# Layer norm, cross-attention and a top-two mixture-of-experts with residual

A Trainium2 kernel in raw Bass, and a series of changes to it. Each change is traced through the code, then its result is given.

For each of four batches the kernel normalises the rows, projects them, attends over the text context and adds the residual, then normalises again and routes every row to two of eight experts. Each row is split into two float16 halves in `send` and scattered by Pool's indirect DMAs into the DRAM buffer `rows`, grouped by expert. The sync queue loads 24 tiles of those rows with `load_rows`; the tensor engine runs `firsts` and `seconds`, the scalar engine `gelu`, the vector engine `split`, `gate` and `result`, and Pool adds the outputs into `out` with `scatter`. The two `proj` banks are shared by all projections in the order of `projection_order`, counted by `proj_full` and `proj_free`. Every cross-engine order is an explicit semaphore count, with each DMA adding 16.

## The inputs

The reference program's inputs, by name, type and shape:

~~~text
x: float32 [4, 512, 256]
ctx_768: float32 [4, 512, 192]
L0_xattn_Wq: float32 [256, 256]
L0_xattn_bq: float32 [256]
L0_xattn_Wk: float32 [192, 256]
L0_xattn_bk: float32 [256]
L0_xattn_Wv: float32 [192, 256]
L0_xattn_bv: float32 [256]
L0_ffn_Wr: float32 [8, 256]
L0_ffn_W1: float32 [8, 1024, 256]
L0_ffn_b1: float32 [8, 1024]
L0_ffn_W2: float32 [8, 256, 1024]
L0_ffn_b2: float32 [8, 256]
~~~

## The kernel

This version passes the check below. Parts that the changes do not touch are left out, as marked.

~~~python
import math
from contextlib import ExitStack
import concourse.bass as bass
from concourse import mybir
F32 = mybir.dt.float32
F16 = mybir.dt.float16
BF16 = mybir.dt.bfloat16
I32 = mybir.dt.int32
ALU = mybir.AluOpType
ACT = mybir.ActivationFunctionType
AX = mybir.AxisListType
P = 128
B, LQ, D = 4, 512, 256
LK, TXT = 512, 192
E, M = 8, 1024
EPS = 1e-5
LEAST = -3e38
SCALE = float(D) ** -0.5
QT = LQ // P
KT = LK // P
NT = B * QT
DC = D // P
MC = M // P
TXT2 = TXT - P
FEAT = TXT + 1
PART = [P, FEAT - P]
N = NT * P
META = 4
ROW = D + META
TR = 2 * P
REGION = TR + N
UNITS = 2 * E
RING = 4
STAGE = list(range(RING + 1)) + [(u - RING - 1) % RING for u in range(RING + 1, UNITS)]
XBUF = 3
WARM2 = 5
WARM3 = 6
MQ = MC // 4
FIRST_E = E - 1
MINI = -(-((B - 2) * LQ - FIRST_E * (P - 1)) // P)
EARLY = -(-(2 * (B - 1) * LQ - MINI * P - E * (TR - 1)) // TR)
BLOCKS = (2 * N - MINI * P - EARLY * TR + E * (P - 1)) // P
SINGLES = E - 1
PAIRS = (BLOCKS - SINGLES) // 2
LATE = PAIRS + SINGLES
SLOTS = EARLY + LATE + MINI
FIRST_LATE = MINI + EARLY
SEG = 2 * E
XB = 2
MB = 4
WARM = 14
def expert_tiles():
    pairs = list(range(EARLY + PAIRS))
    singles = list(range(EARLY + PAIRS, EARLY + LATE))
    alone = EARLY + PAIRS - SINGLES - 1
    first = list(range(EARLY + LATE, SLOTS))
    return first + pairs[:alone] + [s for both in zip(pairs[alone:-1], singles) for s in both] + pairs[-1:]
TILES = expert_tiles()
NTILES = len(TILES)
LAST = NTILES - 1
def is_pair(t):
    return TILES[t] < EARLY + PAIRS
def halves(t):
    return 2 if is_pair(t) else 1
def width(t):
    return P * halves(t)
def chunks(t):
    return MQ * 2 // halves(t)
def groups(t):
    return MC // chunks(t)
BEFORE = [sum(halves(k) for k in range(t)) for t in range(NTILES + 1)]
GROUPS = [sum(groups(k) for k in range(t)) for t in range(NTILES + 1)]
def projection_order():
    def steps(name, b, count):
        return [(name, b, k) for k in range(count)]
    order = steps("a", 0, DC) + steps("qb", 0, 1)
    b = 0
    order += steps("v", 0, KT)[0:1] + steps("xt", 0, 2) + steps("v", 0, KT)[1:3] + steps("q", 0, 2)
    order += steps("v", 0, KT)[3:4] + steps("sum", 0, 1) + steps("xt", b + 1, 2) + steps("q", b + 1, 2)
    order += steps("sum", 1, 1) + steps("v", b + 1, KT)[0:2] + steps("v", b + 1, KT)[2:4]
    for b in range(1, B - 1):
        order += steps("x2t", b - 1, 2) + steps("sum", 2 * b, 1) + steps("logits", b - 1, 1) + steps("xt", b + 1, 2)
        order += steps("q", b + 1, 2) + steps("rank", b - 1, 1) + steps("sum", 2 * b + 1, 1) + steps("v", b + 1, KT)[0:2]
# ... lines 84 to 88 left out
def taken_by_vector(use):
    return use[0] in ("rank", "sum", "qb") or use[0:2] == ("v", 0)
def build(nc, x, ctxT, WqT, bq, WkT, WvB, WrT, W1T, b1, W2T, b2, rows, out):
    uses = projection_order()
    with ExitStack() as ctx:
        def psum(name, shape, dt=F32):
            return ctx.enter_context(nc.psum_tensor(name, shape, dt))
        def sem(name):
            return ctx.enter_context(nc.semaphore(name))
        def sb(name, shape, dt=F32, scope=ctx):
            return scope.enter_context(nc.sbuf_tensor(name, shape, dt))
# ... lines 100 to 172 left out
        def sa(name, shape, dt=F32):
            return sb(name, shape, dt, attn)
# ... lines 175 to 196 left out
        def sm(name, shape, dt=F32):
            return sb(name, shape, dt, moe)
# ... lines 199 to 249 left out
        pads_set = sem("pads_set")
        chosen_ready = sem("chosen_ready")
        gate_ready = sem("gate_ready")
        sent = [sem(f"sent{i}") for i in range(2)]
        staged_in = [sem(f"staged_in{i}") for i in range(RING + 1)]
        squared = sem("squared")
        scale_ready = sem("scale_ready")
# ... lines 257 to 275 left out
        def bank_of(*use):
            return proj[uses[use] % 2]
        def unit_tiles(u):
            e = u // 2
            return (w1h[:, e, :], w1l[:, e, :]) if u % 2 == 0 else (w2h[:, e, :], w2l[:, e, :])
        def rows_in(t):
            return 16 * (t // XB + 1)
        def metas_in(t):
            return 16 * (t // MB + 1)
        def split_of(t, m):
            return GROUPS[t] + m // chunks(t) + 1
        block = ctx.enter_context(nc.Block())
        @block.sync
        def _(sp):
# ... lines 290 to 323 left out
            for u in range(5, UNITS):
# ... lines 325 to 329 left out
                if u == 10:
                    load_ctx(3)
            def load_rows(t):
                if t >= XB:
                    sp.wait_ge(h_full, GROUPS[t - XB + 1])
                if t >= MB:
                    sp.wait_ge(added, 16 * BEFORE[t - MB + 1])
                slot, wide = TILES[t], width(t)
                first = sp.value_load(row_of[0:1, slot:slot + 1], min_val=0, max_val=E * REGION - wide)
                sp.dma_start_transpose(xT[:, t % XB, :, 0:wide],
                                       rows[bass.ds(first, wide), 0:D].bitcast(F16)).then_inc(xt_in[t % XB], 16)
                sp.dma_start(xm[:, t % MB, 0:halves(t), :],
                             rows[bass.ds(first, wide), D:ROW].rearrange("(h p) d -> p h d", p=P)).then_inc(meta_in[t % MB], 16)
            sp.wait_ge(tables_ready, 1)
            sp.wait_ge(pads_set, 16 * E)
            for i in range(2):
                sp.wait_ge(sent[i], 16 * QT * 2)
            sp.wait_ge(s_full, QT * B)
            load_rows(0)
            load_rows(1)
            sp.wait_ge(low_ready, UNITS - 1)
            sp.dma_start(b2_sb[:], b2.partition_broadcast(P)).then_inc(b2_in, 16)
            sp.wait_ge(tables_ready, 2)
            sp.wait_ge(sent[0], 16 * QT * 4)
            for t in range(MINI, FIRST_LATE):
                load_rows(t)
            sp.wait_ge(tables_ready, 3)
            for i in range(2):
                sp.wait_ge(sent[i], 16 * QT * 4)
            for t in range(FIRST_LATE, NTILES):
                load_rows(t)
            sp.wait_ge(spare_set, 16)
# ... lines 362 to 364 left out
        def _(pool):
            nc.gpsimd.memset(busy[:], 1.0).then_inc(busy_set, 1)
            nc.gpsimd.memset(ident[:], 0.0).then_inc(prep, 1)
            nc.gpsimd.memset(ones[:], 1.0).then_inc(prep, 1)
            nc.gpsimd.memset(send[0][:], 0.0).then_inc(prep, 1)
            nc.gpsimd.memset(ones32[:], 1.0)
            nc.gpsimd.memset(half[:], -0.5)
# ... lines 372 to 397 left out
            nc.gpsimd.iota(base[:], pattern=[[REGION, E]], base=TR, channel_multiplier=0, **exact).then_inc(consts, 1)
            pool.wait_ge(consts, 1)
            def rsqrt(which, b, var, done):
                pool.wait_ge(var, b + 1)
                nc.gpsimd.tensor_tensor(rstd[:, which, b * QT:(b + 1) * QT], vare[:, which, b * QT:(b + 1) * QT],
                                        half[:, b * QT:(b + 1) * QT], ALU.pow).then_inc(done, 1)
            def second_over_first(b):
                pool.wait_ge(gap_ready, b + 1)
                nc.gpsimd.tensor_tensor(ratio[:], euler[:], gap[:], ALU.pow).then_inc(ratio_ready, 1)
            def send_rows(b, k, tiles=range(QT)):
                pool.wait_ge(gate_ready, b + 1)
                pool.wait_ge(row_split, 2 * (b + 1))
                for q in tiles:
                    pool.indirect_dma_start(out=rows, out_offset=bass.IndirectOffsetOnAxis(ap=place[:, b, k, q:q + 1], axis=0),
                                            in_=send[b % 2][:, q, :], in_offset=None).then_inc(sent[b % 2], 16)
            rsqrt(0, 0, ln_var, ln_rstd)
            for b in range(B):
                last = b == B - 1
                if not last:
                    rsqrt(0, b + 1, ln_var, ln_rstd)
                if not b:
                    pool.wait_ge(prep, 5)
                    for e in range(E):
                        pool.dma_start(rows[e * REGION:e * REGION + TR, :].rearrange("(h p) d -> p h d", p=P),
                                       send[0][:, 0:2, :]).then_inc(pads_set, 16)
                    pool.dma_start(out[N:N + TR, :].rearrange("(h p) d -> p h d", p=P),
                                   send[0][:, 0:2, 0:D]).then_inc(spare_set, 16)
                if b:
                    second_over_first(b - 1)
                    send_rows(b - 1, 0)
                if not last:
                    rsqrt(1, b, ln2_var, ln2_rstd)
                if b:
                    send_rows(b - 1, 1)
            rsqrt(1, B - 1, ln2_var, ln2_rstd)
            def scatter(t):
                for r in range(halves(t)):
                    pool.wait_ge(y_ready, BEFORE[t] + r + 1)
                    if r == 0:
                        pool.wait_ge(added, 16 * (BEFORE[t] + r))
                    pool.indirect_dma_start(out=out, out_offset=bass.IndirectOffsetOnAxis(
                                                ap=xm[:, t % MB, r, META - 1:META].bitcast(I32), axis=0),
                                            in_=y2[:, t % 2, r, :], in_offset=None, compute_op=ALU.add).then_inc(added, 16)
            second_over_first(B - 1)
            pool.wait_ge(stored, 16 * (B - 1))
            pool.wait_ge(spare_set, 16)
            scatter(0)
            send_rows(B - 1, 0)
            send_rows(B - 1, 1)
            for t in range(1, FIRST_LATE):
                scatter(t)
            pool.wait_ge(stored, 16 * B)
            for t in range(FIRST_LATE, NTILES):
                scatter(t)
        @block.tensor
        def _(pe):
# ... lines 454 to 456 left out
            def begin(use):
# ... lines 458 to 460 left out
                return proj[n % 2]
            def taken(use):
                pe.wait_ge(proj_free[uses[use] % 2], uses[use] // 2 + 1)
            def fold():
# ... lines 465 to 511 left out
            def scores(b, q):
# ... lines 513 to 521 left out
                i.then_inc(s_full, 1)
            def turn_probs(b, q):
                n = QT * b + q
                pe.wait_ge(p_ready, n + 1)
# ... lines 526 to 530 left out
            def attend(b, q):
                n = QT * b + q
                pe.wait_ge(pt_ready, n + 1)
                if n >= 2:
                    pe.wait_ge(x2_ready, n - 1)
                for k in range(KT):
                    i = nc.tensor.matmul(o_ps[n % 2][:, 0:D], probsT[:, n % 2, k, :], v_sb[:, k, :],
                                         start=(k == 0), stop=(k == KT - 1))
                i.then_inc(o_full, 1)
            def turn_normal(b):
                pe.wait_ge(xn2_ready, b + 1)
                turn_rows("x2t", b, xn2)
            def logits(b):
                pe.wait_ge(wr_in, 16)
                bank = begin(("logits", b, 0))
# ... lines 546 to 551 left out
                i.then_inc(proj_full, 1)
            def ranks(b):
                bank = begin(("rank", b, 0))
                pe.wait_ge(chosen_ready, b + 1)
                m = chosen[:].rearrange("p q e -> p (q e)")
                n = QT * E
                nc.tensor.matmul(bank[:, 0:n], before[:], m, start=True, stop=False, skip_group_check=True)
                for k in range(1, QT):
                    nc.tensor.matmul(bank[:, k * E:n], ones[:], m[:, 0:n - k * E], start=False, stop=False,
                                     skip_group_check=True)
                for k in range(QT):
                    i = nc.tensor.matmul(bank[:, n:n + E], ones[:], m[:, k * E:(k + 1) * E], start=False,
                                         stop=(k == QT - 1), skip_group_check=True)
                i.then_inc(proj_full, 1)
            def add_all(e):
# ... lines 567 to 572 left out
                nc.tensor.matmul(bank[:, 0:2], ones32[:], sq[:, 2 * e:2 * e + 2, 0],
                                 start=True, stop=True).then_inc(proj_full, 1)
            def keep_warm(n, bank=o_ps[0]):
                for k in range(n):
                    nc.tensor.matmul(bank[:], busy[:, 0:P], busy[:], start=True, stop=True)
# ... lines 578 to 586 left out
            scores(b, 1)
            scores(b, 2)
            turn_probs(b, 0)
            scores(b, 3)
            turn_probs(b, 1)
            attend(b, 0)
            attend(b, 1)
            turn_x(b + 1)
            turn_probs(b, 2)
            turn_probs(b, 3)
            queries(b + 1)
            add_all(1)
            attend(b, 2)
            attend(b, 3)
            values(b + 1, range(0, 2))
            values(b + 1, range(2, 4))
            for b in range(1, B - 1):
# ... lines 604 to 607 left out
                add_all(2 * b)
                scores(b, 2)
                logits(b - 1)
                attend(b, 0)
                turn_probs(b, 1)
                turn_probs(b, 2)
                scores(b, 3)
                turn_x(b + 1)
                attend(b, 1)
                queries(b + 1)
                turn_probs(b, 3)
                attend(b, 2)
                ranks(b - 1)
                add_all(2 * b + 1)
                attend(b, 3)
                values(b + 1, range(0, 2))
# ... lines 624 to 655 left out
            def expert(t):
                slot = TILES[t]
                if t == 0:
                    pe.wait_ge(tables_ready, 1)
                if t == MINI:
                    pe.wait_ge(tables_ready, 2)
                return pe.value_load(expert_of[0:1, slot:slot + 1], min_val=0, max_val=E - 1)
            def firsts(t, e, s):
                if t == 0:
                    pe.wait_ge(low_ready, 2 * FIRST_E - 1)
                if t == MINI:
                    pe.wait_ge(low_ready, UNITS - 1)
                for piece in range(2 * s * chunks(t), 2 * (s + 1) * chunks(t)):
                    hidden(t, e, piece)
            def seconds(t, e, r, s):
                if t == 0:
                    pe.wait_ge(low_ready, 2 * FIRST_E)
                if t == MINI:
                    pe.wait_ge(low_ready, UNITS)
                for m in range(s * chunks(t), (s + 1) * chunks(t)):
                    second(t, e, r, m)
            b = B - 1
            scores(b, 0)
            scores(b, 1)
            turn_normal(b - 1)
            add_all(2 * b)
            scores(b, 2)
            turn_probs(b, 0)
            logits(b - 1)
            turn_probs(b, 1)
            scores(b, 3)
            attend(b, 0)
            turn_probs(b, 2)
            attend(b, 1)
            ranks(b - 1)
            add_all(2 * b + 1)
            turn_probs(b, 3)
            attend(b, 2)
            attend(b, 3)
            e0 = expert(0)
            firsts(0, e0, 0)
            firsts(0, e0, 1)
            e1 = expert(1)
            firsts(1, e1, 0)
            seconds(0, e0, 0, 0)
            firsts(1, e1, 1)
            seconds(0, e0, 0, 1)
            turn_normal(b)
            seconds(1, e1, 0, 0)
            seconds(1, e1, 0, 1)
            e2 = expert(2)
            logits(b)
            firsts(2, e2, 0)
            firsts(2, e2, 1)
            firsts(2, e2, 2)
            firsts(2, e2, 3)
            ranks(b)
            now = e2
            for t in range(MINI, LAST - 1):
                if t + 1 == FIRST_LATE:
                    pe.wait_ge(tables_ready, 3)
                then = expert(t + 1)
                for s in range(groups(t + 1)):
                    firsts(t + 1, then, s)
                for r in range(halves(t)):
                    for s in range(groups(t)):
                        seconds(t, now, r, s)
                now = then
            then = expert(LAST)
            firsts(LAST, then, 0)
            firsts(LAST, then, 1)
            for s in range(groups(LAST - 1)):
                seconds(LAST - 1, now, 0, s)
            firsts(LAST, then, 2)
            firsts(LAST, then, 3)
            for k in range(2):
                for r in range(2):
                    seconds(LAST, then, r, 2 * k)
                    seconds(LAST, then, r, 2 * k + 1)
        @block.scalar
        def _(act):
            act.dma_start(bq_sb[:], bq).then_inc(b_in, 16)
            act.dma_start(b1_sb[:], b1).then_inc(b_in, 16)
            def take(use, out_ap, in_ap, bias=None, scale=1.0):
                n = uses[use]
                if taken_by_vector(use):
# ... lines 742 to 745 left out
                else:
                    nc.scalar.activation(out_ap, in_ap, ACT.Identity, bias=bias, scale=scale).then_inc(proj_free[n % 2], 1)
            def soft(b, q):
                n = QT * b + q
                act.wait_ge(max_ready, n + 1)
                if n >= 2:
                    act.wait_ge(t_full, n - 1)
                nc.scalar.activation(probs[:, n % 2, :], s_ps[n % 2][:, 0:LK], ACT.Exp, bias=negmax[:, n:n + 1],
                                     accum_out=rowsum[:, n:n + 1]).then_inc(p_ready, 1)
            def take_turned(b, q):
                n = QT * b + q
                act.wait_ge(t_full, n + 1)
# ... lines 758 to 776 left out
            def folded():
                for c in range(DC):
                    take(("a", 0, c), a_sb[:, c, 0:FEAT], bank_of("a", 0, c)[:, 0:FEAT])
            def value(b, k):
                take(("v", b, k), v_sb[:, k, :], bank_of("v", b, k)[:, 0:D])
# ... lines 782 to 786 left out
            def turned_rows(name, b):
                for c in range(DC):
                    take((name, b, c), normT[:, c, :], bank_of(name, b, c)[:])
# ... lines 790 to 795 left out
            def take_logits(b):
                take(("logits", b, 0), lg[:].rearrange("p a b -> p (a b)"), bank_of("logits", b, 0)[:, 0:QT * E])
# ... lines 798 to 814 left out
            turned_rows("xt", b + 1)
            high(1)
            take_turned(b, 2)
            query(b + 1, 0)
            take_turned(b, 3)
            query(b + 1, 1)
            high(u + 2)
            square(u + 4)
            value(b + 1, 0)
            value(b + 1, 1)
            store(b)
            high(u + 3)
            value(b + 1, 2)
            square(u + 5)
            value(b + 1, 3)
            for b in range(1, B - 1):
                u = QT * b
                soft(b, 0)
                turned_rows("x2t", b - 1)
                take_turned(b, 0)
                soft(b, 1)
                take_logits(b - 1)
                soft(b, 2)
                high(u)
                take_turned(b, 1)
                square(u + 2)
                turned_rows("xt", b + 1)
                take_turned(b, 2)
                high(u + 1)
                soft(b, 3)
                query(b + 1, 0)
                square(u + 3)
                query(b + 1, 1)
                take_turned(b, 3)
                square(u + 4)
                high(u + 2)
                value(b + 1, 0)
                value(b + 1, 1)
                value(b + 1, 2)
                high(u + 3)
                square(u + 5)
                store(b)
                value(b + 1, 3)
            def load_gelu():
                nc.scalar.activation(warm[:, 1:2], warm[:, 0:1], ACT.Gelu).then_inc(warmed, 1)
            def expert(t):
                slot = TILES[t]
                if t == 0:
                    act.wait_ge(down_ready, 1)
                    act.wait_ge(tables_ready, 1)
                if t == MINI:
                    act.wait_ge(tables_ready, 2)
                return act.value_load(expert_of[0:1, slot:slot + 1], min_val=0, max_val=E - 1)
            def gelu(t, s, e):
# ... lines 869 to 880 left out
            b = B - 1
            u = QT * b
            soft(b, 0)
            turned_rows("x2t", b - 1)
            soft(b, 1)
            square(u + 2)
            take_turned(b, 0)
            take_logits(b - 1)
            soft(b, 2)
            take_turned(b, 1)
            high(u)
            soft(b, 3)
            square(u + 3)
            take_turned(b, 2)
            take_turned(b, 3)
            high(u + 1)
            load_gelu()
            high(u + 2)
            high(u + 3)
            e1 = expert(1)
            e0 = expert(0)
            gelu(0, 0, e0)
            gelu(0, 1, e0)
            gelu(1, 0, e1)
            store(b)
            gelu(1, 1, e1)
            turned_rows("x2t", b)
            take_logits(b)
            for t in range(MINI, NTILES):
                if t == FIRST_LATE:
                    act.wait_ge(tables_ready, 3)
                e = expert(t)
                for s in range(groups(t)):
                    gelu(t, s, e)
        @block.vector
        def _(dve):
# ... lines 917 to 922 left out
            def after(name):
                dve.wait_ge(chain, at[name])
# ... lines 925 to 965 left out
            def ln1_apply(b, q):
                if q == 0:
                    dve.wait_ge(ln_rstd, b + 1)
                    if b:
                        dve.wait_ge(proj_full, uses["xt", b - 1, 1] + 1)
                i = normal(0, b, q, xn[:, q, :], x_sb[b % XBUF][:, q, :])
                if q == QT - 1:
                    i.then_inc(xn_ready, 1)
            def ln2_apply(b):
                dve.wait_ge(ln2_rstd, b + 1)
                if b:
                    dve.wait_ge(proj_full, uses["x2t", b - 1, 1] + 1)
                    dve.wait_ge(row_split, 2 * b)
                for q in range(QT):
                    i = normal(1, b, q, xn2[:, q, :], x_sb[b % XBUF][:, q, :])
                i.then_inc(xn2_ready, 1)
            def halves_of(b):
                return (send[b % 2][:, :, k * (D // 2):(k + 1) * (D // 2)].bitcast(F16) for k in range(2))
            def rows_high(b):
                dve.wait_ge(xn2_ready, b + 1)
                if b >= 2:
                    dve.wait_ge(sent[b % 2], 32 * QT * (b // 2))
                if b == 0:
                    dve.wait_ge(pads_set, 16 * E)
                    dve.wait_ge(spare_set, 16)
                high, rest = halves_of(b)
                nc.vector.tensor_copy(high, xn2[:]).then_inc(row_split, 1)
            def rows_low(b):
                dve.wait_ge(row_split, 2 * b + 1)
                high, rest = halves_of(b)
                nc.vector.tensor_tensor(rest, xn2[:], high, ALU.subtract).then_inc(row_split, 1)
            def row_max(b, q):
                n = QT * b + q
                dve.wait_ge(s_full, n + 1)
                nc.vector.tensor_reduce(negmax[:, n:n + 1], s_ps[n % 2][:, 0:LK], AX.X, ALU.max,
                                        negate=True).then_inc(max_ready, 1)
            def invert(b, q):
                n = QT * b + q
                dve.wait_ge(p_ready, n + 1)
                nc.vector.reciprocal(rowinv[:, n:n + 1], rowsum[:, n:n + 1]).then_inc(inv_ready, 1)
            def residual(b, q):
                n = QT * b + q
                dve.wait_ge(inv_ready, n + 1)
# ... lines 1009 to 1037 left out
            def scales_down():
                after("power")
                nc.vector.tensor_scalar(down[:], power[:], 2.0 ** 23, 49 * 2.0 ** 23, ALU.mult, ALU.add).then_inc(down_ready, 1)
# ... lines 1041 to 1052 left out
            def wide(a):
                return a.unsqueeze(2).to_broadcast([P, QT, E])
            first_one, second_one = picks[:, 0], picks[:, 1]
            def extra(b):
                return send[b % 2][:, :, D:ROW]
# ... lines 1058 to 1061 left out
            def route_less(b):
                after("top")
                mark("less_top", nc.vector.tensor_tensor(less_top[:], lg[:], wide(top[:]), ALU.subtract))
# ... lines 1065 to 1068 left out
            def route_first8(b):
                after("first_at")
                mark("first8", nc.vector.tensor_reduce(extra(b)[:, :, 2], first_at[:], AX.X, ALU.max))
            def route_first_one(b):
                after("first8")
                mark("first_one", nc.vector.tensor_tensor(first_one, rank8[:], wide(extra(b)[:, :, 2]), ALU.is_equal))
# ... lines 1075 to 1078 left out
            def route_gap(b):
                after("others")
                nc.vector.tensor_reduce(gap[:], others[:], AX.X, ALU.max).then_inc(gap_ready, 1)
            def route_second_at(b):
                dve.wait_ge(gap_ready, b + 1)
                mark("second_at", nc.vector.tensor_tensor(second_at[:], others[:], wide(gap[:]), ALU.is_equal))
            def route_second_rank(b):
                after("second_at")
                mark("second_rank", nc.vector.tensor_tensor(second_rank[:], second_at[:], rank8[:], ALU.mult))
            def route_second8(b):
                after("second_rank")
                mark("second8", nc.vector.tensor_reduce(second8[:], second_rank[:], AX.X, ALU.max))
            def route_second_one(b):
                after("second8")
                mark("second_one", nc.vector.tensor_tensor(second_one, rank8[:], wide(second8[:]), ALU.is_equal))
            def route_chosen(b):
                after("second_one")
                nc.vector.tensor_tensor(chosen[:], first_one, second_one, ALU.add).then_inc(chosen_ready, 1)
# ... lines 1097 to 1109 left out
            def gate_sum(b):
                nc.vector.tensor_copy(extra(b)[:, :, 3].bitcast(I32), token[:, QT * b:QT * (b + 1)])
                dve.wait_ge(ratio_ready, b + 1)
                mark("exp_sum", nc.vector.tensor_scalar(exp_sum[:], ratio[:], 1.0, None, ALU.add))
            def gate_first(b):
                after("exp_sum")
                mark("gate_first", nc.vector.reciprocal(extra(b)[:, :, 0], exp_sum[:]))
            def gate_second(b):
                after("gate_first")
                nc.vector.tensor_tensor(extra(b)[:, :, 1], ratio[:], extra(b)[:, :, 0], ALU.mult)
            def place_next(b):
                n = uses["rank", b, 0]
                bank = proj[n % 2]
                dve.wait_ge(proj_full, n + 1)
                ahead = nextrow[:, b, :].unsqueeze(1).to_broadcast([P, QT, E])
                mark("next_at", nc.vector.tensor_tensor(next_at[:], bank[:, 0:QT * E].rearrange("p (q e) -> p q e", e=E),
                                                        ahead, ALU.add))
                nc.vector.tensor_tensor(nextrow[:, b + 1, :], bank[:, QT * E:QT * E + E], nextrow[:, b, :],
                                        ALU.add).then_inc(proj_free[n % 2], 1)
            def place_picks(b):
                after("next_at")
                nc.vector.tensor_tensor(place_of[:, 0], next_at[:], first_one, ALU.mult)
                mark("place_of", nc.vector.tensor_tensor(place_of[:, 1], next_at[:], second_one, ALU.mult))
            def place_sums(b):
                after("place_of")
                nc.vector.tensor_reduce(place[:, b, :, :], place_of[:], AX.X, ALU.max).then_inc(gate_ready, 1)
            def per_slot(a, n, k):
                return a.unsqueeze(2).to_broadcast([P, n, k])
            def per_part(a, n, k):
                return a.unsqueeze(1).to_broadcast([P, n, k])
            first = slice(0, FIRST_E)
            first_slots = slice(EARLY + LATE, SLOTS)
            def counted(b):
                n = uses["rank", b, 0]
                dve.wait_ge(proj_free[n % 2], n // 2 + 1)
# ... lines 1145 to 1151 left out
            def first_float():
                after("whole")
                mark("whole_f", nc.vector.tensor_copy(whole_f[:, first], whole[:, first]))
# ... lines 1155 to 1255 left out
            def late_rows():
# ... lines 1257 to 1271 left out
                nc.vector.tensor_tensor(again[:, EARLY:EARLY + LATE], late_offset[:], late_start[:], ALU.subtract)
                nc.vector.tensor_copy(row_of[:, EARLY:EARLY + LATE], late_start[:]).then_inc(tables_ready, 1)
            def ln1_moments(b):
                for q in range(QT):
                    ln1_moment(b, q)
# ... lines 1277 to 1283 left out
            b = 0
            u = 0
            ln1_moments(0)
            ln1_applied(0)
            query_bias()
            first_value(0)
            first_value(1)
            first_value(2)
            set_out()
            first_value(3)
            row_max(0, 0)
            scale_bounds(0)
            scale_power(0)
            scale_up(0)
            invert(0, 0)
            row_max(0, 1)
            row_max(0, 2)
            ln1_moments(1)
            row_max(0, 3)
            low(0, 0)
            ln1_applied(1)
            residual(0, 0)
            invert(0, 1)
            low(0, 1)
            low(1, 0)
            scale_bounds(1)
            scale_power(1)
            scale_up(1)
            ln2_moment(0, 0)
            residual(0, 1)
            invert(0, 2)
            ln2_moment(0, 1)
            residual(0, 2)
            low(1, 1)
            ln2_moment(0, 2)
            invert(0, 3)
            residual(0, 3)
            low(2, 0)
            ln2_moment(0, 3)
            aggregate(1, 0)
            add_eps(1, 0)
            low(2, 1)
            ln2_apply(0)
            for b in range(1, B - 1):
                u = QT * b
                row_max(b, 0)
                ln1_moment(b + 1, 0)
                ln1_moment(b + 1, 1)
                low(u - 1, 0)
                rows_high(b - 1)
                scale_bounds(2 * b)
                ln1_moment(b + 1, 2)
                row_max(b, 1)
                ln1_moment(b + 1, 3)
                invert(b, 0)
                row_max(b, 2)
                scale_power(2 * b)
                aggregate(0, b + 1)
                add_eps(0, b + 1)
                route_top(b - 1)
                scale_up(2 * b)
                low(u - 1, 1)
                rows_low(b - 1)
                ln1_apply(b + 1, 0)
                ln1_apply(b + 1, 1)
                ln1_apply(b + 1, 2)
                ln1_apply(b + 1, 3)
                route_less(b - 1)
                low(u, 0)
                route_first_at(b - 1)
                row_max(b, 3)
                low(u, 1)
                residual(b, 0)
                route_first8(b - 1)
                route_first_one(b - 1)
                route_others(b - 1)
                invert(b, 1)
                invert(b, 2)
                ln2_moment(b, 0)
                route_gap(b - 1)
                route_second_at(b - 1)
                residual(b, 1)
                route_second_rank(b - 1)
                route_second8(b - 1)
                low(u + 1, 0)
                route_second_one(b - 1)
                route_chosen(b - 1)
                gate_sum(b - 1)
                low(u + 1, 1)
                ln2_moment(b, 1)
                gate_first(b - 1)
                place_next(b - 1)
                scale_bounds(2 * b + 1)
                gate_second(b - 1)
                place_picks(b - 1)
                invert(b, 3)
                place_sums(b - 1)
                scale_power(2 * b + 1)
                scale_up(2 * b + 1)
                residual(b, 2)
                residual(b, 3)
                ln2_moment(b, 2)
                ln2_moment(b, 3)
                low(u + 2, 0)
                aggregate(1, b)
                add_eps(1, b)
                low(u + 2, 1)
                ln2_apply(b)
            def split(t, s, e):
                if t == 0:
                    dve.wait_ge(low_ready, 2 * FIRST_E)
                dve.wait_ge(g_ready, GROUPS[t] + s + 1)
                m, n = slice(s * chunks(t), (s + 1) * chunks(t)), slice(0, width(t))
                by = up[:, bass.ds(e * 2, 1), 1:2].rearrange("p a n -> p (a n)").bitcast(F32)
                nc.vector.tensor_scalar(gh[:, t % 2, m, n], g[:, m, n], by, None, ALU.mult).then_inc(g_high, 1)
                dve.wait_ge(g_high, GROUPS[t] + s + 1)
                nc.vector.scalar_tensor_tensor(out=gl[:, t % 2, m, n], in0=g[:, m, n], scalar=by, in1=gh[:, t % 2, m, n],
                                               op0=ALU.mult, op1=ALU.subtract).then_inc(gs_ready, 1)
            def gate(t):
                dve.wait_ge(meta_in[t % MB], metas_in(t))
                slot, n = TILES[t], slice(0, halves(t))
                rank = rank_of[:, slot:slot + 1]
                first, second, choice = (xm[:, t % MB, n, c] for c in range(3))
                nc.vector.scalar_tensor_tensor(out=gates[:, 0, n], in0=choice, scalar=rank, in1=first,
                                               op0=ALU.is_equal, op1=ALU.mult)
                link(nc.vector.scalar_tensor_tensor(out=gates[:, 1, n], in0=choice, scalar=rank, in1=second,
                                                    op0=ALU.not_equal, op1=ALU.mult))
                link(nc.vector.tensor_tensor(gates[:, 2, n], gates[:, 0, n], gates[:, 1, n], ALU.add))
                nc.vector.scalar_tensor_tensor(out=gates[:, 3, n], in0=lane[:, n], scalar=again[:, slot:slot + 1],
                                               in1=gates[:, 2, n], op0=ALU.is_ge, op1=ALU.mult).then_inc(gated, 1)
            def result(t, r, e):
                if t == 0:
                    dve.wait_ge(b2_in, 16)
                    dve.wait_ge(down_ready, 2)
                    dve.wait_ge(low_ready, UNITS)
                if t >= 2 and r == 0:
                    dve.wait_ge(added, 16 * BEFORE[t - 1])
                if r == 0:
                    dve.wait_ge(gated, t + 1)
                dve.wait_ge(y_full, BEFORE[t] + r + 1)
                nc.vector.scalar_tensor_tensor(out=y1[:, r, :], in0=y_ps[(BEFORE[t] + r) % 2][:, 0:D], scalar=undo[:, bass.ds(e, 1)],
                                               in1=b2_sb[:, bass.ds(e, 1), :].rearrange("p a n -> p (a n)"),
                                               op0=ALU.mult, op1=ALU.add).then_inc(y_biased, 1)
                dve.wait_ge(y_biased, BEFORE[t] + r + 1)
                nc.vector.tensor_scalar(y2[:, t % 2, r, :], y1[:, r, :], gates[:, 3, r:r + 1], None,
                                        ALU.mult).then_inc(y_ready, 1)
            def expert(t):
                slot = TILES[t]
                if t == 0:
                    dve.wait_ge(tables_ready, 1)
                if t == MINI:
                    dve.wait_ge(tables_ready, 2)
                return dve.value_load(expert_of[0:1, slot:slot + 1], min_val=0, max_val=E - 1)
            b = B - 1
            u = QT * b
            row_max(b, 0)
            first_have()
            row_max(b, 1)
            first_units()
            low(u - 1, 0)
            low(u - 1, 1)
            first_float()
            scale_bounds(2 * b)
            first_scan()
            first_begin()
            rows_high(b - 1)
            first_expert()
            row_max(b, 2)
            scale_power(2 * b)
            route_top(b - 1)
            first_hot()
            route_less(b - 1)
            scale_up(2 * b)
            first_rows()
            route_first_at(b - 1)
            rows_low(b - 1)
            route_first8(b - 1)
            row_max(b, 3)
            route_first_one(b - 1)
            first_at_row()
            route_others(b - 1)
            route_gap(b - 1)
            route_second_at(b - 1)
            first_done()
            invert(b, 0)
            invert(b, 1)
            route_second_rank(b - 1)
            residual(b, 0)
            route_second8(b - 1)
            invert(b, 2)
            route_second_one(b - 1)
            ln2_moment(b, 0)
            route_chosen(b - 1)
            gate_sum(b - 1)
            low(u, 0)
            gate_first(b - 1)
            place_next(b - 1)
            gate_second(b - 1)
            place_picks(b - 1)
            scale_bounds(2 * b + 1)
            place_sums(b - 1)
            scale_power(2 * b + 1)
            invert(b, 3)
            residual(b, 1)
            scale_up(2 * b + 1)
            early_have()
            early_units()
            ln2_moment(b, 1)
            early_float()
            low(u, 1)
            scales_down()
            early_scan()
            scales_undo()
            residual(b, 2)
            early_begin()
            ln2_moment(b, 2)
            early_experts()
            residual(b, 3)
            early_hots()
            low(u + 1, 0)
            ln2_moment(b, 3)
            early_rows()
            aggregate(1, b)
            early_ats()
            e0 = expert(0)
            low(u + 1, 1)
            add_eps(1, b)
            low(u + 2, 0)
            split(0, 0, e0)
            split(0, 1, e0)
            e1 = expert(1)
            early_done()
            ln2_apply(b)
            low(u + 2, 1)
            split(1, 0, e1)
            split(1, 1, e1)
            rows_high(b)
            low(u + 3, 0)
            low(u + 3, 1)
            gate(0)
            route_top(b)
            rows_low(b)
            route_less(b)
            result(0, 0, e0)
            route_first_at(b)
            route_first8(b)
            route_first_one(b)
            route_others(b)
            route_gap(b)
            e2 = expert(2)
            route_second_at(b)
            route_second_rank(b)
            route_second8(b)
            route_second_one(b)
            split(2, 0, e2)
            route_chosen(b)
            split(2, 1, e2)
            gate_sum(b)
            split(2, 2, e2)
            place_next(b)
            gate_first(b)
            place_picks(b)
            gate_second(b)
            place_sums(b)
            gate(1)
            result(1, 0, e1)
            split(2, 3, e2)
            before, now = e1, e2
            for t in range(MINI, LAST - 1):
                if t > MINI:
                    result(t - 1, halves(t - 1) - 1, before)
                if t + 1 == FIRST_LATE:
                    dve.wait_ge(tables_ready, 3)
                then = expert(t + 1)
                for s in range(groups(t + 1)):
# ... lines 1559 to 1568 left out
            then = expert(LAST)
            split(LAST, 0, then)
            split(LAST, 1, then)
            gate(LAST - 1)
            result(LAST - 1, 0, now)
            split(LAST, 2, then)
            split(LAST, 3, then)
            gate(LAST)
            result(LAST, 0, then)
            result(LAST, 1, then)
def kernel(x, ctx_768, L0_xattn_Wq, L0_xattn_bq, L0_xattn_Wk, L0_xattn_bk, L0_xattn_Wv, L0_xattn_bv,
# ... lines 1580 to 1583 left out
    def lay(a, *axes):
        a = np.asarray(a)
        return np.ascontiguousarray(a.transpose(*axes) if axes else a)
# ... lines 1587 to 1600 left out
    args = [nc.dram_tensor(n, a.shape, mybir.dt.from_np(a.dtype), kind="ExternalInput").ap() for n, a in arrays.items()]
    out = nc.dram_tensor("out", (N + TR, D), F32, kind="ExternalOutput").ap()
    rows = nc.dram_tensor("rows", (E * REGION, ROW), F32).ap()
# ... lines 1604 to 1607 left out
~~~

## The check

Each version is built for the chip and then run in the instruction-level simulator with its race detector on. The run must end, and the outputs must be finite and agree with the reference within bounds. A version can fail by a data race (a PSUM bank conflict among them), a semaphore race, a deadlock, NaN or inf, wrong values, a read of memory that it has not written, or a refusal by the build. The simulator fills memory that was never written with NaN and refuses most reads of bytes that still belong to an earlier tile.

## Change 1, to the kernel above

~~~diff
--- before.py
+++ after.py
@@ -47,7 +47,7 @@
 FIRST_LATE = MINI + EARLY
 SEG = 2 * E
 XB = 2
-MB = 4
+MB = 6
 WARM = 14
 def expert_tiles():
     pairs = list(range(EARLY + PAIRS))
@@ -347,11 +347,12 @@
             sp.wait_ge(s_full, QT * B)
             load_rows(0)
             load_rows(1)
+            sp.wait_ge(tables_ready, 2)
+            sp.wait_ge(sent[0], 16 * QT * 4)
+            load_rows(MINI)
             sp.wait_ge(low_ready, UNITS - 1)
             sp.dma_start(b2_sb[:], b2.partition_broadcast(P)).then_inc(b2_in, 16)
-            sp.wait_ge(tables_ready, 2)
-            sp.wait_ge(sent[0], 16 * QT * 4)
-            for t in range(MINI, FIRST_LATE):
+            for t in range(MINI + 1, FIRST_LATE):
                 load_rows(t)
             sp.wait_ge(tables_ready, 3)
             for i in range(2):
@@ -404,10 +405,13 @@
             def second_over_first(b):
                 pool.wait_ge(gap_ready, b + 1)
                 nc.gpsimd.tensor_tensor(ratio[:], euler[:], gap[:], ALU.pow).then_inc(ratio_ready, 1)
-            def send_rows(b, k, tiles=range(QT)):
+            def send_rows(b, k, tiles=range(QT), paced=False):
                 pool.wait_ge(gate_ready, b + 1)
                 pool.wait_ge(row_split, 2 * (b + 1))
                 for q in tiles:
+                    behind = k * QT + q - 1
+                    if paced and behind > 0:
+                        pool.wait_ge(sent[b % 2], 16 * (2 * QT * (b // 2) + behind))
                     pool.indirect_dma_start(out=rows, out_offset=bass.IndirectOffsetOnAxis(ap=place[:, b, k, q:q + 1], axis=0),
                                             in_=send[b % 2][:, q, :], in_offset=None).then_inc(sent[b % 2], 16)
             rsqrt(0, 0, ln_var, ln_rstd)
@@ -424,12 +428,14 @@
                                    send[0][:, 0:2, 0:D]).then_inc(spare_set, 16)
                 if b:
                     second_over_first(b - 1)
-                    send_rows(b - 1, 0)
+                    send_rows(b - 1, 0, paced=last)
                 if not last:
                     rsqrt(1, b, ln2_var, ln2_rstd)
-                if b:
-                    send_rows(b - 1, 1)
+                    if b:
+                        send_rows(b - 1, 1)
+            send_rows(B - 2, 1, range(0, 2), paced=True)
             rsqrt(1, B - 1, ln2_var, ln2_rstd)
+            send_rows(B - 2, 1, range(2, QT), paced=True)
             def scatter(t):
                 for r in range(halves(t)):
                     pool.wait_ge(y_ready, BEFORE[t] + r + 1)
@@ -442,9 +448,13 @@
             pool.wait_ge(stored, 16 * (B - 1))
             pool.wait_ge(spare_set, 16)
             scatter(0)
-            send_rows(B - 1, 0)
-            send_rows(B - 1, 1)
-            for t in range(1, FIRST_LATE):
+            send_rows(B - 1, 0, range(0, 2), paced=True)
+            scatter(1)
+            send_rows(B - 1, 0, range(2, QT), paced=True)
+            send_rows(B - 1, 1, range(0, 2), paced=True)
+            scatter(2)
+            send_rows(B - 1, 1, range(2, QT), paced=True)
+            for t in range(3, FIRST_LATE):
                 scatter(t)
             pool.wait_ge(stored, 16 * B)
             for t in range(FIRST_LATE, NTILES):
@@ -697,8 +707,8 @@
             firsts(0, e0, 1)
             e1 = expert(1)
             firsts(1, e1, 0)
+            firsts(1, e1, 1)
             seconds(0, e0, 0, 0)
-            firsts(1, e1, 1)
             seconds(0, e0, 0, 1)
             turn_normal(b)
             seconds(1, e1, 0, 0)
@@ -709,7 +719,6 @@
             firsts(2, e2, 1)
             firsts(2, e2, 2)
             firsts(2, e2, 3)
-            ranks(b)
             now = e2
             for t in range(MINI, LAST - 1):
                 if t + 1 == FIRST_LATE:
@@ -717,21 +726,21 @@
                 then = expert(t + 1)
                 for s in range(groups(t + 1)):
                     firsts(t + 1, then, s)
+                    if t == MINI and s == 1:
+                        ranks(b)
                 for r in range(halves(t)):
                     for s in range(groups(t)):
                         seconds(t, now, r, s)
                 now = then
             then = expert(LAST)
-            firsts(LAST, then, 0)
-            firsts(LAST, then, 1)
+            for s in range(groups(LAST) - 1):
+                firsts(LAST, then, s)
             for s in range(groups(LAST - 1)):
                 seconds(LAST - 1, now, 0, s)
-            firsts(LAST, then, 2)
-            firsts(LAST, then, 3)
-            for k in range(2):
-                for r in range(2):
-                    seconds(LAST, then, r, 2 * k)
-                    seconds(LAST, then, r, 2 * k + 1)
+            firsts(LAST, then, groups(LAST) - 1)
+            for r in range(halves(LAST)):
+                for s in range(groups(LAST)):
+                    seconds(LAST, then, r, s)
         @block.scalar
         def _(act):
             act.dma_start(bq_sb[:], bq).then_inc(b_in, 16)
@@ -1540,14 +1549,14 @@
             split(2, 1, e2)
             gate_sum(b)
             split(2, 2, e2)
-            place_next(b)
             gate_first(b)
-            place_picks(b)
-            gate_second(b)
-            place_sums(b)
             gate(1)
             result(1, 0, e1)
+            gate_second(b)
             split(2, 3, e2)
+            place_next(b)
+            place_picks(b)
+            place_sums(b)
             before, now = e1, e2
             for t in range(MINI, LAST - 1):
                 if t > MINI:
@@ -1569,9 +1578,9 @@
             then = expert(LAST)
             split(LAST, 0, then)
             split(LAST, 1, then)
+            split(LAST, 2, then)
             gate(LAST - 1)
             result(LAST - 1, 0, now)
-            split(LAST, 2, then)
             split(LAST, 3, then)
             gate(LAST)
             result(LAST, 0, then)
~~~

It enlarges `MB`, paces the later `send_rows` calls with waits on `sent` between scatters, loads tile `MINI` earlier, and reorders tensor and vector work around `ranks(b)` and the last tile. Two things are to be checked: whether each paced wait on `sent[b % 2]` has a value that proves which DMAs have landed, and whether `ranks(b)` and `place_next(b)` are reached in their new positions without a circular wait.

Batch 0 puts eight DMAs, 128 counts, on `sent[0]`, and `rows_high(2)` awaits them all before batch 2 may send. In `send_rows(b - 1, 0, paced=last)` with b - 1 = 2, `behind` is -1 at q = 0 and 0 at q = 1, so both DMAs go out unpaced. At q = 2 `behind` is 1: Pool waits for 16 × (8 + 1) = 144 with ten DMAs, worth 160, issued.

The Trainium skill's page "DMA: Bandwidth & Descriptors" says that 16 engines each add 1 on their own and that two DMAs in flight on one semaphore mix their steps. Steps of q = 1 can thus make up the 144 while q = 0 is unfinished, so the wait proves neither landing: a semaphore race. On a chip no data would suffer, since the row loads await the full 256.

`ranks(b)` needs `route_chosen(b)`, which DVE issues before `split(2, 1, e2)`. `place_next(b)` stands after `split(2, 3, e2)`, and the early tiles need no row of batch 3, so no circle forms there.

Verdict: it fails with a semaphore race.

Result: the version failed with a semaphore race.

~~~text
SemaphoreRace: Pool (I-790) waits for semaphore $141 sent0 >= 144, which can be met by Pool (I-784) (incremented it to 144) and also by Pool (I-787) (incremented it to 160): on hardware the wait may pass after either.
~~~

## Change 2, to the kernel above

~~~diff
--- before.py
+++ after.py
@@ -442,9 +442,15 @@
             pool.wait_ge(stored, 16 * (B - 1))
             pool.wait_ge(spare_set, 16)
             scatter(0)
-            send_rows(B - 1, 0)
-            send_rows(B - 1, 1)
-            for t in range(1, FIRST_LATE):
+            for k in range(2):
+                for q in range(0, QT, 2):
+                    if k or q:
+                        landed = 2 * QT * ((B - 1) // 2) + QT * k + q
+                        pool.wait_ge(sent[(B - 1) % 2], 16 * landed)
+                    send_rows(B - 1, k, range(q, q + 2))
+                if k == 0:
+                    scatter(1)
+            for t in range(2, FIRST_LATE):
                 scatter(t)
             pool.wait_ge(stored, 16 * B)
             for t in range(FIRST_LATE, NTILES):
~~~

It splits the last batch's `send_rows` into pairs of tiles, each pair after the first behind a wait on `sent`, and moves `scatter(1)` between the two picks. Two things are to be checked: whether each `16 * landed` equals the full count of all DMAs issued so far on `sent[(B - 1) % 2]`, and whether `y_ready` can reach what `scatter(1)` awaits before the remaining rows are sent.

`sent[(B - 1) % 2]` is `sent[1]`, which counts batches 1 and 3. Batch 1 issues eight DMAs, and `rows_high(3)` awaits `32 * QT * (b // 2)` = 128 before `row_split` can reach the 8 that batch 3's sends need. So batch 3 starts from a full 128. The new waits use `landed` = 8 + 4k + q: 10 after two sends, 12 after four, 14 after six. Pool has issued exactly 10, 12 and 14 DMAs there, so 160, 192 and 224 are each reached only when every one of them has landed in full.

`scatter(1)` awaits `y_ready` of `BEFORE[1] + 0 + 1` = 2 and `added` of 16, the latter from `scatter(0)`. On DVE `result(1, 0, e1)` follows `place_sums(b)`, whose `gate_ready` the sends already awaited. It needs `y_full` from `seconds(1, e1, 0, 1)` and the metadata of `load_rows(1)`, which, of the row sends, awaits only those of batches 0 and 1. The sync queue asks for 256 on `sent[1]` only before tile `FIRST_LATE` = 6. Nothing behind `y_ready` 2 needs the remaining four sends, so Pool goes on.

Verdict: it passes the check.

Result: the version passed the check.

## Change 3, to the kernel above

~~~diff
--- before.py
+++ after.py
@@ -47,7 +47,7 @@
 FIRST_LATE = MINI + EARLY
 SEG = 2 * E
 XB = 2
-MB = 4
+MB = 6
 WARM = 14
 def expert_tiles():
     pairs = list(range(EARLY + PAIRS))
@@ -250,7 +250,7 @@
         pads_set = sem("pads_set")
         chosen_ready = sem("chosen_ready")
         gate_ready = sem("gate_ready")
-        sent = [sem(f"sent{i}") for i in range(2)]
+        sent = [sem(f"sent{i}") for i in range(4)]
         staged_in = [sem(f"staged_in{i}") for i in range(RING + 1)]
         squared = sem("squared")
         scale_ready = sem("scale_ready")
@@ -342,20 +342,22 @@
                              rows[bass.ds(first, wide), D:ROW].rearrange("(h p) d -> p h d", p=P)).then_inc(meta_in[t % MB], 16)
             sp.wait_ge(tables_ready, 1)
             sp.wait_ge(pads_set, 16 * E)
-            for i in range(2):
-                sp.wait_ge(sent[i], 16 * QT * 2)
+            for i in range(4):
+                sp.wait_ge(sent[i], 16 * QT)
             sp.wait_ge(s_full, QT * B)
             load_rows(0)
             load_rows(1)
+            sp.wait_ge(tables_ready, 2)
+            for i in range(2):
+                sp.wait_ge(sent[i], 16 * QT * 2)
+            load_rows(MINI)
             sp.wait_ge(low_ready, UNITS - 1)
             sp.dma_start(b2_sb[:], b2.partition_broadcast(P)).then_inc(b2_in, 16)
-            sp.wait_ge(tables_ready, 2)
-            sp.wait_ge(sent[0], 16 * QT * 4)
-            for t in range(MINI, FIRST_LATE):
+            for t in range(MINI + 1, FIRST_LATE):
                 load_rows(t)
             sp.wait_ge(tables_ready, 3)
-            for i in range(2):
-                sp.wait_ge(sent[i], 16 * QT * 4)
+            for i in range(4):
+                sp.wait_ge(sent[i], 16 * QT * 2)
             for t in range(FIRST_LATE, NTILES):
                 load_rows(t)
             sp.wait_ge(spare_set, 16)
@@ -404,10 +406,13 @@
             def second_over_first(b):
                 pool.wait_ge(gap_ready, b + 1)
                 nc.gpsimd.tensor_tensor(ratio[:], euler[:], gap[:], ALU.pow).then_inc(ratio_ready, 1)
-            def send_rows(b, k, tiles=range(QT)):
+            def send_rows(b, k, tiles=range(QT), paced=False):
                 pool.wait_ge(gate_ready, b + 1)
                 pool.wait_ge(row_split, 2 * (b + 1))
                 for q in tiles:
+                    behind = k * QT + q - 1
+                    if paced and behind > 0:
+                        pool.wait_ge(sent[b % 2], 16 * (2 * QT * (b // 2) + behind))
                     pool.indirect_dma_start(out=rows, out_offset=bass.IndirectOffsetOnAxis(ap=place[:, b, k, q:q + 1], axis=0),
                                             in_=send[b % 2][:, q, :], in_offset=None).then_inc(sent[b % 2], 16)
             rsqrt(0, 0, ln_var, ln_rstd)
@@ -424,12 +429,14 @@
                                    send[0][:, 0:2, 0:D]).then_inc(spare_set, 16)
                 if b:
                     second_over_first(b - 1)
-                    send_rows(b - 1, 0)
+                    send_rows(b - 1, 0, paced=last)
                 if not last:
                     rsqrt(1, b, ln2_var, ln2_rstd)
-                if b:
-                    send_rows(b - 1, 1)
+                    if b:
+                        send_rows(b - 1, 1)
+            send_rows(B - 2, 1, range(0, 2), paced=True)
             rsqrt(1, B - 1, ln2_var, ln2_rstd)
+            send_rows(B - 2, 1, range(2, QT), paced=True)
             def scatter(t):
                 for r in range(halves(t)):
                     pool.wait_ge(y_ready, BEFORE[t] + r + 1)
@@ -442,9 +449,13 @@
             pool.wait_ge(stored, 16 * (B - 1))
             pool.wait_ge(spare_set, 16)
             scatter(0)
-            send_rows(B - 1, 0)
-            send_rows(B - 1, 1)
-            for t in range(1, FIRST_LATE):
+            send_rows(B - 1, 0, range(0, 2), paced=True)
+            scatter(1)
+            send_rows(B - 1, 0, range(2, QT), paced=True)
+            send_rows(B - 1, 1, range(0, 2), paced=True)
+            scatter(2)
+            send_rows(B - 1, 1, range(2, QT), paced=True)
+            for t in range(3, FIRST_LATE):
                 scatter(t)
             pool.wait_ge(stored, 16 * B)
             for t in range(FIRST_LATE, NTILES):
@@ -697,8 +708,8 @@
             firsts(0, e0, 1)
             e1 = expert(1)
             firsts(1, e1, 0)
+            firsts(1, e1, 1)
             seconds(0, e0, 0, 0)
-            firsts(1, e1, 1)
             seconds(0, e0, 0, 1)
             turn_normal(b)
             seconds(1, e1, 0, 0)
@@ -709,7 +720,6 @@
             firsts(2, e2, 1)
             firsts(2, e2, 2)
             firsts(2, e2, 3)
-            ranks(b)
             now = e2
             for t in range(MINI, LAST - 1):
                 if t + 1 == FIRST_LATE:
@@ -717,6 +727,8 @@
                 then = expert(t + 1)
                 for s in range(groups(t + 1)):
                     firsts(t + 1, then, s)
+                    if t == MINI and s == 1:
+                        ranks(b)
                 for r in range(halves(t)):
                     for s in range(groups(t)):
                         seconds(t, now, r, s)
@@ -984,7 +996,8 @@
             def rows_high(b):
                 dve.wait_ge(xn2_ready, b + 1)
                 if b >= 2:
-                    dve.wait_ge(sent[b % 2], 32 * QT * (b // 2))
+                    for i in range(2):
+                        dve.wait_ge(sent[2 * (b % 2) + i], 16 * QT * (b // 2))
                 if b == 0:
                     dve.wait_ge(pads_set, 16 * E)
                     dve.wait_ge(spare_set, 16)
@@ -1540,14 +1553,14 @@
             split(2, 1, e2)
             gate_sum(b)
             split(2, 2, e2)
-            place_next(b)
             gate_first(b)
-            place_picks(b)
-            gate_second(b)
-            place_sums(b)
             gate(1)
             result(1, 0, e1)
+            gate_second(b)
             split(2, 3, e2)
+            place_next(b)
+            place_picks(b)
+            place_sums(b)
             before, now = e1, e2
             for t in range(MINI, LAST - 1):
                 if t > MINI:
~~~

It enlarges `MB`, makes `sent` four semaphores with new waits, paces later `send_rows` calls, and reorders loads, scatters, `ranks(b)` and `place_next(b)`. Two things are to be checked: whether every `sent` semaphore awaited by the sync queue and `rows_high` receives enough increments from `send_rows`, and whether each paced wait on `sent[b % 2]` has a value that proves which DMAs have landed.

`send_rows` still increments `sent[b % 2]`, so batch 0 puts eight DMAs on `sent[0]`: 16 to 64 for k = 0, then 80 to 128 for k = 1. With `paced` false, Pool waits on no `sent` count between them. `rows_high(2)` now waits for `16 * QT * (b // 2)` = 64. The Trainium skill's page "DMA: Bandwidth & Descriptors" says that counts of DMAs in flight on one semaphore mix, so the k = 1 sends can help to meet 64. `tensor_copy(high, xn2[:])` then overwrites `send[0]` while batch 0's DMAs may still read it. That is a semaphore race, and on a chip the data could be harmed by it.

The sync queue also awaits 64 on `sent[2]` and `sent[3]`, to which `send_rows` gives nothing. That second fault is a stall, visible only when all else has stopped; `rows_high(2)` stands on DVE ahead of `split(0, 0, e0)` and needs no loaded tile, so its race is met first.

The paced waits lag too: at q = 2 of batch 2, 144 is asked with 160 issued. They stand behind `row_split` 6, hence after `rows_high(2)`.

Verdict: it fails with a semaphore race.

Result: the version failed with a semaphore race.

~~~text
SemaphoreRace: DVE (I-10614) waits for semaphore $141 sent0 >= 64, which can be met by Pool (I-723) (incremented it to 16), Pool (I-726) (incremented it to 32), Pool (I-729) (incremented it to 48), Pool (I-732) (incremented it to 64) and also by Pool (I-739) (incremented it to 80), Pool (I-742) (incremented it to 96), Pool (I-745) (incremented it to 112), Pool (I-748) (incremented it to 128): on hardware the wait may pass after either.
~~~

## Change 4, to the kernel above

~~~diff
--- before.py
+++ after.py
@@ -47,7 +47,7 @@
 FIRST_LATE = MINI + EARLY
 SEG = 2 * E
 XB = 2
-MB = 4
+MB = 6
 WARM = 14
 def expert_tiles():
     pairs = list(range(EARLY + PAIRS))
@@ -250,7 +250,7 @@
         pads_set = sem("pads_set")
         chosen_ready = sem("chosen_ready")
         gate_ready = sem("gate_ready")
-        sent = [sem(f"sent{i}") for i in range(2)]
+        sent = [sem(f"sent{i}") for i in range(4)]
         staged_in = [sem(f"staged_in{i}") for i in range(RING + 1)]
         squared = sem("squared")
         scale_ready = sem("scale_ready")
@@ -347,15 +347,17 @@
             sp.wait_ge(s_full, QT * B)
             load_rows(0)
             load_rows(1)
+            sp.wait_ge(tables_ready, 2)
+            for i in range(2):
+                sp.wait_ge(sent[i], 16 * QT * 2)
+            load_rows(MINI)
             sp.wait_ge(low_ready, UNITS - 1)
             sp.dma_start(b2_sb[:], b2.partition_broadcast(P)).then_inc(b2_in, 16)
-            sp.wait_ge(tables_ready, 2)
-            sp.wait_ge(sent[0], 16 * QT * 4)
-            for t in range(MINI, FIRST_LATE):
+            for t in range(MINI + 1, FIRST_LATE):
                 load_rows(t)
             sp.wait_ge(tables_ready, 3)
-            for i in range(2):
-                sp.wait_ge(sent[i], 16 * QT * 4)
+            for i in range(4):
+                sp.wait_ge(sent[i], 16 * QT * 2)
             for t in range(FIRST_LATE, NTILES):
                 load_rows(t)
             sp.wait_ge(spare_set, 16)
@@ -404,12 +406,16 @@
             def second_over_first(b):
                 pool.wait_ge(gap_ready, b + 1)
                 nc.gpsimd.tensor_tensor(ratio[:], euler[:], gap[:], ALU.pow).then_inc(ratio_ready, 1)
-            def send_rows(b, k, tiles=range(QT)):
+            def send_rows(b, k, tiles=range(QT), paced=False):
                 pool.wait_ge(gate_ready, b + 1)
                 pool.wait_ge(row_split, 2 * (b + 1))
                 for q in tiles:
+                    landing = sent[2 * (b % 2) + q % 2]
+                    ahead = (k * QT + q) // 2
+                    if paced and ahead:
+                        pool.wait_ge(landing, 16 * (QT * (b // 2) + ahead))
                     pool.indirect_dma_start(out=rows, out_offset=bass.IndirectOffsetOnAxis(ap=place[:, b, k, q:q + 1], axis=0),
-                                            in_=send[b % 2][:, q, :], in_offset=None).then_inc(sent[b % 2], 16)
+                                            in_=send[b % 2][:, q, :], in_offset=None).then_inc(landing, 16)
             rsqrt(0, 0, ln_var, ln_rstd)
             for b in range(B):
                 last = b == B - 1
@@ -424,12 +430,14 @@
                                    send[0][:, 0:2, 0:D]).then_inc(spare_set, 16)
                 if b:
                     second_over_first(b - 1)
-                    send_rows(b - 1, 0)
+                    send_rows(b - 1, 0, paced=last)
                 if not last:
                     rsqrt(1, b, ln2_var, ln2_rstd)
-                if b:
-                    send_rows(b - 1, 1)
+                    if b:
+                        send_rows(b - 1, 1)
+            send_rows(B - 2, 1, range(0, 2), paced=True)
             rsqrt(1, B - 1, ln2_var, ln2_rstd)
+            send_rows(B - 2, 1, range(2, QT), paced=True)
             def scatter(t):
                 for r in range(halves(t)):
                     pool.wait_ge(y_ready, BEFORE[t] + r + 1)
@@ -442,9 +450,13 @@
             pool.wait_ge(stored, 16 * (B - 1))
             pool.wait_ge(spare_set, 16)
             scatter(0)
-            send_rows(B - 1, 0)
-            send_rows(B - 1, 1)
-            for t in range(1, FIRST_LATE):
+            send_rows(B - 1, 0, range(0, 2), paced=True)
+            scatter(1)
+            send_rows(B - 1, 0, range(2, QT), paced=True)
+            send_rows(B - 1, 1, range(0, 2), paced=True)
+            scatter(2)
+            send_rows(B - 1, 1, range(2, QT), paced=True)
+            for t in range(3, FIRST_LATE):
                 scatter(t)
             pool.wait_ge(stored, 16 * B)
             for t in range(FIRST_LATE, NTILES):
@@ -697,8 +709,8 @@
             firsts(0, e0, 1)
             e1 = expert(1)
             firsts(1, e1, 0)
+            firsts(1, e1, 1)
             seconds(0, e0, 0, 0)
-            firsts(1, e1, 1)
             seconds(0, e0, 0, 1)
             turn_normal(b)
             seconds(1, e1, 0, 0)
@@ -709,7 +721,6 @@
             firsts(2, e2, 1)
             firsts(2, e2, 2)
             firsts(2, e2, 3)
-            ranks(b)
             now = e2
             for t in range(MINI, LAST - 1):
                 if t + 1 == FIRST_LATE:
@@ -717,6 +728,8 @@
                 then = expert(t + 1)
                 for s in range(groups(t + 1)):
                     firsts(t + 1, then, s)
+                    if t == MINI and s == 1:
+                        ranks(b)
                 for r in range(halves(t)):
                     for s in range(groups(t)):
                         seconds(t, now, r, s)
@@ -984,7 +997,8 @@
             def rows_high(b):
                 dve.wait_ge(xn2_ready, b + 1)
                 if b >= 2:
-                    dve.wait_ge(sent[b % 2], 32 * QT * (b // 2))
+                    for i in range(2):
+                        dve.wait_ge(sent[2 * (b % 2) + i], 16 * QT * (b // 2))
                 if b == 0:
                     dve.wait_ge(pads_set, 16 * E)
                     dve.wait_ge(spare_set, 16)
@@ -1540,14 +1554,14 @@
             split(2, 1, e2)
             gate_sum(b)
             split(2, 2, e2)
-            place_next(b)
             gate_first(b)
-            place_picks(b)
-            gate_second(b)
-            place_sums(b)
             gate(1)
             result(1, 0, e1)
+            gate_second(b)
             split(2, 3, e2)
+            place_next(b)
+            place_picks(b)
+            place_sums(b)
             before, now = e1, e2
             for t in range(MINI, LAST - 1):
                 if t > MINI:
~~~

It enlarges `MB`, spreads row sends over four `sent` semaphores by batch and tile parity, paces later sends, and reorders loads, scatters and `ranks(b)`. Two things are to be checked: whether the rows read by `load_rows(0)` and `load_rows(1)` have landed once the unchanged first waits on `sent[0]` and `sent[1]` pass, and whether each paced wait on `landing` counts every DMA issued earlier on it.

Pool issues batch 1's sends, on `sent[2]` and `sent[3]`, before batch 2's, on `sent[0]` and `sent[1]`. Each of the latter two gets four DMAs from batch 0 and four from batch 2, so `16 * QT * 2` = 128 counts all of both. The Trainium skill's page "DMA: Bandwidth & Descriptors" says that all 16 engines post the +1 of a Pool DMA, as a write that lands after every earlier write of that engine. Batch 2's full count therefore shows batch 1's rows landed as well. Batch 2's last sends stand behind `rsqrt(1, B - 1, ln2_var, ln2_rstd)`, which needs batch 3's attention; PE issues `attend(b, 3)` before `expert(0)`, and DVE issues `add_eps(1, b)` before `split(0, 0, e0)`, so no circle arises.

With j = k × 4 + q, `landing` goes by the parity of j, and `ahead` = j // 2 is the number of earlier sends of that parity. At j = 2 Pool waits for 16 × (4 + 1) = 80 with five issued; at j = 7 for 112 with seven. The older batch's four are full already: `rows_high(b)` awaits 64 on both semaphores before `row_split`. Each wait is the full count.

Verdict: it passes the check.

Result: the version passed the check.

## Change 5, on top of change 4

~~~diff
--- before.py
+++ after.py
@@ -342,8 +342,8 @@
                              rows[bass.ds(first, wide), D:ROW].rearrange("(h p) d -> p h d", p=P)).then_inc(meta_in[t % MB], 16)
             sp.wait_ge(tables_ready, 1)
             sp.wait_ge(pads_set, 16 * E)
-            for i in range(2):
-                sp.wait_ge(sent[i], 16 * QT * 2)
+            for i in range(4):
+                sp.wait_ge(sent[i], 16 * QT)
             sp.wait_ge(s_full, QT * B)
             load_rows(0)
             load_rows(1)
@@ -735,16 +735,14 @@
                         seconds(t, now, r, s)
                 now = then
             then = expert(LAST)
-            firsts(LAST, then, 0)
-            firsts(LAST, then, 1)
+            for s in range(groups(LAST) - 1):
+                firsts(LAST, then, s)
             for s in range(groups(LAST - 1)):
                 seconds(LAST - 1, now, 0, s)
-            firsts(LAST, then, 2)
-            firsts(LAST, then, 3)
-            for k in range(2):
-                for r in range(2):
-                    seconds(LAST, then, r, 2 * k)
-                    seconds(LAST, then, r, 2 * k + 1)
+            firsts(LAST, then, groups(LAST) - 1)
+            for r in range(halves(LAST)):
+                for s in range(groups(LAST)):
+                    seconds(LAST, then, r, s)
         @block.scalar
         def _(act):
             act.dma_start(bq_sb[:], bq).then_inc(b_in, 16)
~~~

It makes the sync queue wait on all four `sent` semaphores before the first loads, and regroups the tensor engine's `firsts` and `seconds` for the last tile. Two things are to be checked: whether `16 * QT` on each `sent` semaphore covers every row that `load_rows(0)` and `load_rows(1)` read, and whether the new tensor order meets the unchanged `split` and `result` order without a circular wait.

In the version it starts from, `landing` is `sent[2 * (b % 2) + q % 2]`: batch 0 puts four DMAs on each of `sent[0]` and `sent[1]`, batch 1 four on each of `sent[2]` and `sent[3]`. `16 * QT` = 64 is the full count of those batches, whose rows tiles 0 and 1 read. Later sends cannot help to reach it: batch 2 awaits `row_split` 6, behind `rows_high(2)`, which itself awaits 64 on `sent[0]` and `sent[1]`. Batch 3 stands behind `rows_high(3)` in the same way for the other two.

`groups(LAST)` is 4 and `groups(LAST - 1)` is 2. PE now issues firsts 0, 1, 2, the seconds of tile 22, first 3, then the seconds by r. Tile 22's splits precede `split(LAST, 0, then)` on DVE, so its seconds need no split of tile 23. They raise `y_full` to 37, which frees `result(LAST - 1, 0, now)` and then `split(LAST, 2, then)`. ACT issues its four gelus of tile 23 without that result. The seconds of r = 0 then r = 1 give 38 and 39, the order in which DVE takes them, in banks 1 and 0 of `y_ps`.

Verdict: it passes the check.

Result: the version passed the check.

## Change 6, on top of change 2

~~~diff
--- before.py
+++ after.py
@@ -445,7 +445,7 @@
             for k in range(2):
                 for q in range(0, QT, 2):
                     if k or q:
-                        landed = 2 * QT * ((B - 1) // 2) + QT * k + q
+                        landed = QT * B + QT * k + q
                         pool.wait_ge(sent[(B - 1) % 2], 16 * landed)
                     send_rows(B - 1, k, range(q, q + 2))
                 if k == 0:
~~~

It replaces the base term of `landed`, the count awaited between pairs of the last batch's row sends, with `QT * B`. Two things are to be checked: whether each wait for `16 * landed` shows that all earlier sends on `sent[(B - 1) % 2]` have landed in full, and whether the DMAs issued before each wait can bring that semaphore to the awaited value.

`sent[(B - 1) % 2]` is `sent[1]`, which gets 16 per send from batches 1 and 3, eight sends each. At k = 0, q = 2 Pool has issued batch 1's eight and two of batch 3, worth 160. `landed` is now 4 × 4 + 0 + 2 = 18, so the wait asks for 288. A count that high could not be met early by a mix of partial increments.

It cannot be met at all. The ten issued DMAs stop at 160, and the other six stand behind this wait on the same queue; all sixteen together would give only 256. Pool waits for itself.

The rest follows. `scatter(1)` is behind the wait, so `added` stays at the 16 of `scatter(0)`. With `MB` = 4, `load_rows(5)` needs 16 × `BEFORE[2]` = 32 and stops the sync queue; PE then lacks tile 5 for its firsts and ACT lacks `h_full` for tile 5. On DVE `result(3, 0, ...)` needs the same 32. None of these engines adds to `sent[1]`, so the circle closes on Pool and the kernel never ends.

Verdict: it deadlocks.

Result: the version deadlocked.

~~~text
DeadlockException: Deadlock detected!
simulate(): machine quiescent with 5 timeline(s) still parked — deadlock:
  Core 0: PL waits for an instruction of its own.
  Core 0: PL is stuck at I-831 (EventSemaphore, just before kernel.py:411): sent1 (Sem142) is 160 and must be >= 288. PL I-834 (DMACopy, kernel.py:411) would add 16, but comes 2 instructions after this wait, on the same engine; 5 more instructions would add to it.
  Core 0: ACT is stuck at I-8648 (EventSemaphore, just before kernel.py:883): h_full (Sem164) is 16 and must be >= 17. PE I-2903 (Matmult, kernel.py:643) would add 1, but comes 20 instructions after I-2859, where PE is stuck; 61 more instructions would add to it.
[cut]
~~~
